# A change to a kernel

A Trainium2 kernel in raw Bass. Each change is traced through the code before it is run; then its result is given, and at the end why.

## The inputs

From the reference program:

~~~python
kernel_name = 'mk_seq_preln_d4_jaxref_r8_d32b67'
~~~

The reference program's inputs, by name, type and shape:

~~~text
L0_attn_hidden_states: float32 [2, 1024, 128]
L0_attn_w_attn: float32 [128, 384]
L0_attn_b_attn: float32 [384]
L0_attn_w_proj: float32 [128, 128]
L0_attn_b_proj: float32 [128]
L0_ffn_w_gate: int32 [384, 128]
L0_ffn_w_up: int32 [384, 128]
L0_ffn_w_down: int32 [128, 384]
L1_attn_Wq: float32 [128, 128]
L1_attn_bq: float32 [128]
L1_attn_Wk: float32 [128, 128]
L1_attn_bk: float32 [128]
L1_attn_Wv: float32 [128, 128]
L1_attn_bv: float32 [128]
L1_ffn_base_W: float32 [128, 128]
L1_ffn_base_b: float32 [128]
L1_ffn_shared_A: float32 [16, 128]
L1_ffn_shared_B: float32 [128, 16]
L1_ffn_routed_A: float32 [6, 16, 128]
L1_ffn_routed_B: float32 [6, 128, 16]
L1_ffn_router_W: float32 [6, 128]
L1_ffn_router_b: float32 [6]
L2_attn_Wq: float32 [128, 128]
L2_attn_bq: float32 [128]
L2_attn_Wk: float32 [128, 128]
L2_attn_bk: float32 [128]
L2_attn_Wv: float32 [128, 128]
L2_attn_bv: float32 [128]
L2_attn_Wo: float32 [128, 128]
L2_attn_bo: float32 [128]
L2_ffn_gate_w: float32 [128, 8]
L2_ffn_w1: float32 [8, 128, 256]
L2_ffn_b1: float32 [8, 256]
L2_ffn_w2: float32 [8, 256, 128]
L2_ffn_b2: float32 [8, 128]
L2_ffn_ln_g: float32 [8, 128]
L2_ffn_ln_b: float32 [8, 128]
L3_attn_W_qkv: float32 [128, 3072]
L3_attn_RF: float32 [16, 64, 64]
L3_attn_W_out: float32 [1024, 128]
L3_attn_b_out: float32 [128]
L3_ffn_gate_w: float32 [8, 128]
L3_ffn_w1: float32 [8, 512, 128]
L3_ffn_w2: float32 [8, 128, 512]
L3_ffn_w3: float32 [8, 512, 128]
~~~

## The kernel

This version passes the check below. Parts that the changes do not touch are left out, as marked.

~~~python
import collections
import itertools
from contextlib import ExitStack
import numpy as np
import concourse.bass as bass
from concourse import mybir
F32 = mybir.dt.float32
BF16 = mybir.dt.bfloat16
F32R = mybir.dt.float32r
I32 = mybir.dt.int32
ALU = mybir.AluOpType
ACT = mybir.ActivationFunctionType
AX = mybir.AxisListType
P = 128
B, S, D = 2, 1024, 128
T = B * S
NT = T // P
CH = 512
NC = T // CH
TPC = CH // P
LN_EPS = 1e-5
class Part:
    def __init__(self, ready, tensor=None, vector=None, scalar=None, gpsimd=None, sync=None,
                 before_norm=None, bias=None, early=True):
        self.ready, self.before_norm, self.bias, self.early = ready, before_norm or {}, bias, early
        self.tensor, self.vector, self.scalar, self.gpsimd, self.sync = tensor, vector, scalar, gpsimd, sync
class Norm:
    def __init__(self, nc, m, k, before, biased, counted):
# ... lines 29 to 34 stand in the diff
        return NC * self.k + c + 1
    def biased_value(self, c):
        return NC * self.biased + c + 1
    def split_xnT(self):
        self.split = tuple(self.m.rounded.take(name, [P, T], F32R) for name in ("x_high", "x_low"))
        self.m.splits += 1
        return self.split
    def split_value(self, c):
        return NC * self.splits_before + c + 1
# ... lines 44 to 46 left out
        return self.m.loaded[area], 16 * self.m.loads[area]
    def done(self, c):
# ... lines 49 to 61 stand in the diff
        self.counted_stats += 1
        dve.wait_ge(*self.before.ready[c])
        for t in range(c * TPC, (c + 1) * TPC):
            last = nc.vector.bn_stats(m.stats[:, t, :], m.x[:, t, :])
        last.then_inc(m.ln_var, 1)
        dve.wait_ge(m.ln_var, 2 * self.value(c) - 1)
# ... lines 68 to 80 stand in the diff
        if self.k == 0:
            pool.wait_ge(m.set_up, 2)
        for c in range(NC):
# ... lines 84 to 97 stand in the diff
        nc, m = self.nc, self.m
        if c == 0 and self.k == 0:
            pool.wait_ge(m.consts_in, 16 * (2 + len(BIASES)))
# ... lines 101 to 115 stand in the diff
            for j in range(TPC):
                last = nc.tensor.transpose(m.ps[:, self.banks[n % len(self.banks)], j * P:(j + 1) * P], m.xn[:, n * TPC + j, :], m.ident[:, :])
# ... lines 118 to 129 stand in the diff
                act.wait_ge(m.ln_xnT, self.value(n))
                nc.scalar.activation(self.split[0][:, n * CH:(n + 1) * CH], m.xnT[:, n * CH:(n + 1) * CH], ACT.Copy).then_inc(m.x_high_set, 1)
            self.copied += 1
def l0_attn(nc, m, A, sem, sb, norm):
    H, HD, PAD, GH = 16, 8, 32, 4
    G = H // GH
    UNITS = B * G
    TB = S // P
# ... lines 138 to 156 left out
    before = sb("l0a_before", [P, CH + P], BF16)
# ... lines 158 to 172 left out
    o = m.xn
    oT = numT[:, 0, :]
# ... lines 175 to 180 stand in the diff
    stack_in = [sem(f"l0a_stack_in{n}") for n in range(BUFS)]
    mrows_in = [sem(f"l0a_mrows_in{n}") for n in range(BUFS)]
# ... lines 183 to 187 left out
    x_done = m.x_done
# ... lines 189 to 194 left out
    def probs(g):
        i = g % RING
        return m.xnT[:, :].rearrange("p (h n) -> p h n", h=GH) if i == 0 else ring[:, i - 1, :, :]
# ... lines 198 to 262 left out
    BANK, FREED, EXPS = {}, {}, {}
# ... lines 264 to 521 left out
    def vector(dve, after):
# ... lines 523 to 575 left out
        def divide(u, qc):
# ... lines 577 to 579 left out
            turned = m.ps[:, BANK["turn_num", u, qc], :].rearrange("p (t h e) -> p t h e", h=GH, e=PAD)
# ... lines 581 to 584 left out
            nc.vector.tensor_tensor(o[:, t0:t0 + TPC, g * GH * HD:(g + 1) * GH * HD].rearrange("p t (h e) -> p t h e", e=HD),
                                    turned[:, :, :, 0:HD], r.unsqueeze(3).broadcast_to([P, TPC, GH, HD]), ALU.mult).then_inc(o_set, 1)
# ... lines 587 to 590 left out
        for c in range(NC):
# ... lines 592 to 594 left out
            nc.vector.tensor_tensor(xs, m.ps[:, c, :].rearrange("p (j d) -> p j d", d=D), xs, ALU.add).then_inc(x_done, 1)
# ... lines 596 to 603 left out
    return Part([(x_done, norm.done(c)) for c in range(NC)], tensor=tensor, vector=vector, scalar=scalar, gpsimd=gpsimd, sync=sync,
                before_norm={"gpsimd": set_ones}, bias="L0_attn_b_proj")
def l0_ffn(nc, m, A, sem, sb, norm):
    F = 384
    FT = F // P
# ... lines 609 to 616 left out
    w_in, w_all = norm.loads(1)
    w_set = sem("l0f_w_set")
    up_done = sem("l0f_up_done")
    sg_done, h_done = sem("l0f_sg_done"), sem("l0f_h_done")
    down_done, x_done = sem("l0f_down_done"), m.x_done
    def sync(sp):
        sp.dma_start(wi[:, :, :], A["L0_ffn_w"]).then_inc(w_in, 16)
    def widen(act):
        act.wait_ge(w_in, w_all)
        nc.scalar.activation(w_up[:, :, :], wi[:, 0:2, :], ACT.Copy).then_inc(w_set, 1)
        nc.scalar.activation(w_down[:, :], wi[:, 2, :], ACT.Copy, scale=SCALE * SCALE).then_inc(w_set, 1)
    def tensor(pe):
        def gates(c):
            norm.wait_xnT(pe, c)
            cs = slice(c * CH, (c + 1) * CH)
            for f in range(FT):
                s = c * FT + f
                if s >= 2:
                    pe.wait_ge(h_done, s - 1)
                for half in range(2):
                    out, lhsT = m.ps[:, 2 * (s % 2) + half, :], w_up[:, half, f * P:(f + 1) * P]
                    nc.tensor.matmul(out, lhsT, x_high[:, cs], start=True, stop=False)
                    nc.tensor.matmul(out, lhsT, x_low[:, cs], start=False, stop=True).then_inc(up_done, 1)
        def down(c):
            if c >= 2:
                pe.wait_ge(x_done, norm.done(c - 2))
            for f in range(FT):
                pe.wait_ge(h_done, c * FT + f + 1)
                for j in range(TPC):
                    mm = nc.tensor.matmul(m.ps[:, 4 + c % 2, j * P:(j + 1) * P], hT[:, c % 2, f, j * P:(j + 1) * P],
                                          w_down[:, f * P:(f + 1) * P], start=(f == 0 and j == 0), stop=(f == FT - 1), skip_group_check=True)
# ... lines 648 to 654 left out
    def scalar(act):
        for s in range(NC * FT):
            norm.copy_xnT(act, s // FT + 1)
            act.wait_ge(up_done, 2 * s + 1)
            nc.scalar.activation(sg[:, s % 2, :], m.ps[:, 2 * (s % 2), :], ACT.Silu, scale=SCALE).then_inc(sg_done, 1)
    def vector(dve, after):
        def add(c):
# ... lines 662 to 677 stand in the diff
    H, HD = 16, 8
    HB = NT // 2
# ... lines 680 to 684 left out
    bcol = sb("l1a_bcol", [P, 2])
    bwide = sb("l1a_bwide", [P, 2, P])
    bias = sb("l1a_bias", [P, 5, D])
# ... lines 688 to 693 left out
    w_in, w_all = norm.loads(8)
# ... lines 695 to 697 left out
    step, exps, x_done = sem("l1a_step"), sem("l1a_exps"), sem("l1a_x_done")
    ORDER = [t for half in range(2) for pos in range(2) for t in range(pos * HB + half * TPC, pos * HB + half * TPC + TPC)]
    def sync(sp):
# ... lines 701 to 703 left out
        sp.dma_start(w[:, 4, :], A["L1_attn_wkvT"][:, 1, :]).then_inc(w_in, 16)
        sp.dma_start(bcol[:, :], A["L1_attn_bcol"]).then_inc(w_in, 16)
# ... lines 706 to 716 stand in the diff
        for j in range(2):
            nc.tensor.matmul(m.ps[:, 0, j * P:(j + 1) * P], wqk[:, j, :], rope[:, :], start=True, stop=True)
# ... lines 719 to 724 stand in the diff
    def tensor(pe):
        pe.wait_ge(rot_set, 1)
        for n, t in enumerate(ORDER):
# ... lines 728 to 732 left out
            nc.tensor.matmul(m.ps[:, n % 4, 0:width], m.xnT[:, t * P:(t + 1) * P], cols, start=True, stop=True).then_inc(mm_done, 1)
    def scalar(act):
        norm.copy_xnT(act, NC - 1)
        for half in range(2):
            act.wait_ge(step, STEPS * half + 4)
            nc.scalar.activation(ex[:, :, :], sc[:, :, :], ACT.Exp, scale=SCALE).then_inc(exps, 1)
    STEPS = 11
    def vector(dve, after):
        count = [0]
        def then(ins):
            ins.then_inc(step, 1)
            count[0] += 1
            dve.wait_ge(step, count[0])
        for n, t in enumerate(ORDER):
            dve.wait_ge(mm_done, n + 1)
            dst, k, b0 = (kv0[:, t, :, :], 2, 0) if t < HB else (qkv1[:, t - HB, :, :], 3, 2)
            nc.vector.tensor_tensor(dst, m.ps[:, n % 4, 0:k * D].rearrange("p (a d) -> p a d", d=D), bias[:, b0:b0 + k, :],
                                    ALU.add).then_inc(taken, 1)
        for half in range(2):
# ... lines 752 to 762 left out
            then(nc.vector.tensor_tensor(sc[:, :, :], sc[:, :, :], mx[:, :].unsqueeze(1).broadcast_to([P, 2, TPC * H]), ALU.subtract))
            x0 = m.x[:, hs, :]
            x1 = m.x[:, HB + half * TPC:HB + (half + 1) * TPC, :]
            nc.vector.scalar_tensor_tensor(out=x0, in0=v0, scalar=0.5, in1=x0, op0=ALU.mult, op1=ALU.add).then_inc(x_done, 1)
            after(dve, half)
# ... lines 768 to 772 left out
            split = lambda a: a.rearrange("p t (h e) -> p t h e", e=HD)
            part = lambda j: prod[:, j, :].rearrange("p (t h e) -> p t h e", h=H, e=HD)
            then(nc.vector.tensor_tensor(part(0), split(v0), weight(0), ALU.mult))
            then(nc.vector.tensor_tensor(part(1), split(v1), weight(1), ALU.mult))
            then(nc.vector.tensor_tensor(prod[:, 0, :], prod[:, 0, :], prod[:, 1, :], ALU.add))
            then(nc.vector.tensor_tensor(x1, x1, tile(prod[:, 0, :]), ALU.add))
            assert count[0] == STEPS * (half + 1)
# ... lines 780 to 786 stand in the diff
    HID = (E + 1) * R
    W = HID + E
# ... lines 789 to 793 left out
    e_, sel_, wte = (sb(f"l1f_{n}", [P, NT, EP]) for n in ("e", "sel", "wte"))
    z, tot, f1 = (sb(f"l1f_{n}", [P, NT]) for n in ("z", "tot", "f1"))
# ... lines 796 to 801 stand in the diff
    y_mm, x_done = sem("l1f_y_mm"), m.x_done
    def sync(sp):
# ... lines 804 to 806 left out
    def tensor(pe):
        pe.wait_ge(w_in, w_all)
        for c in range(NC):
            norm.wait_xnT(pe, c)
            for j in range(TPC):
                t = c * TPC + j
                mm = nc.tensor.matmul(m.ps[:, c, j * W:(j + 1) * W], m.xnT[:, t * P:(t + 1) * P], wa[:, :], start=True, stop=True)
            mm.then_inc(h_mm, 1)
        norm.wait_xnT(pe, NC - 1)
        for c in range(NC + 1):
            if c < NC:
# ... lines 818 to 822 left out
                mm.then_inc(turned, 1)
            if c:
                b = c - 1
                pe.wait_ge(hT_set, b + 1)
                if b >= 2:
                    pe.wait_ge(x_done, norm.done(b - 2))
                for j in range(TPC):
                    t = b * TPC + j
                    y = m.ps[:, 6 + b % 2, j * P:(j + 1) * P]
                    nc.tensor.matmul(y, m.xnT[:, t * P:(t + 1) * P], base[:, :], start=(j == 0), stop=False, skip_group_check=True)
                    mm = nc.tensor.matmul(y, hT[:, b % 2, j * P:(j + 1) * P], wb[:, :], start=False, stop=True, skip_group_check=True)
                mm.then_inc(y_mm, 1)
    def scalar(act):
# ... lines 836 to 838 left out
        for c in range(NC):
            act.wait_ge(turned, c + 1)
            if c >= 2:
                act.wait_ge(y_mm, c - 1)
            nc.scalar.activation(hT[:, c % 2, :], m.ps[0:HID, 4 + c % 2, :], ACT.Copy).then_inc(hT_set, 1)
    STEP_D = 3 + RANK_STEPS
    def vector(dve, after):
        count = [0]
        def then(ins):
            ins.then_inc(step, 1)
            count[0] += 1
            dve.wait_ge(step, count[0])
        L = r.logits
        then(nc.vector.memset(L[:, :, E:EP], -3e38))
        dve.wait_ge(w_in, w_all)
        hview = lambda c: m.ps[:, c, 0:TPC * W].rearrange("p (j w) -> p j w", w=W)
        for c in range(NC):
            dve.wait_ge(h_mm, c + 1)
            ts = slice(c * TPC, (c + 1) * TPC)
            nc.vector.tensor_copy(h[:, ts, E * R:HID], hview(c)[:, :, E * R:HID])
            ins = nc.vector.tensor_tensor(L[:, ts, 0:E], hview(c)[:, :, HID:W], rb[:, :].unsqueeze(1).broadcast_to([P, TPC, E]), ALU.add)
# ... lines 860 to 875 left out
        for c in range(NC):
            ts = slice(c * TPC, (c + 1) * TPC)
            for j in range(TPC):
                t = c * TPC + j
                ins = nc.vector.tensor_tensor(h[:, t, 0:E * R].rearrange("p (e r) -> p e r", r=R),
# ... lines 881 to 890 left out
def l2_attn(nc, m, A, sem, sb, norm):
    H, HD = 16, 8
    G = H // 4
    PAD = 32
    TB = S // P
# ... lines 896 to 903 left out
    early = sb("l2a_early", [P, NT * D])
# ... lines 905 to 916 left out
    norm.bias_late = True
    w_in, w_all = norm.loads(6)
# ... lines 919 to 924 left out
    x_done = m.x_done
# ... lines 926 to 1053 left out
    def vector(dve, after):
# ... lines 1055 to 1062 left out
        for n in range(2 * NC):
            if n + 1 < 2 * NC:
                lower(n + 1)
            if n % 2:
# ... lines 1067 to 1069 left out
                ts = slice(c * TPC, (c + 1) * TPC)
# ... lines 1071 to 1090 left out
        def divide(t):
            dve.wait_ge(n_turned, t + 1)
            turned = m.ps[:, 5, :].rearrange("p (h e) -> p h e", e=PAD)
            nc.vector.tensor_scalar(den[:, t % 2, :], turned[:, :, HD], 1e-6, None, ALU.add).then_inc(den_set, 1)
# ... lines 1095 to 1099 left out
        def add(c):
# ... lines 1101 to 1103 left out
            nc.vector.tensor_tensor(xs, m.ps[:, 6, :].rearrange("p (j d) -> p j d", d=D), xs, ALU.add).then_inc(x_done, 1)
# ... lines 1105 to 1115 left out
    return Part([(x_done, norm.done(c)) for c in range(NC)], tensor=tensor, vector=vector, scalar=scalar, gpsimd=gpsimd, sync=sync,
                before_norm={"gpsimd": clear}, bias="L2_attn_bo", early=False)
def l2_ffn(nc, m, A, sem, sb, norm):
    E, F = 8, 256
    FT = F // P
    W1, W2, B1 = 0, F, 2 * F
    EPS = 1e-6
    STEPS = E * NC
# ... lines 1124 to 1126 left out
    w1_high, w1_low = (m.rounded.take(f"l2f_w1_{n}", [P, 2, F], F32R) for n in ("high", "low"))
# ... lines 1128 to 1130 left out
    gate = sb("l2f_gate", [P, E])
# ... lines 1132 to 1137 left out
    hT = sb("l2f_hT", [P, 2, FT, CH])
# ... lines 1139 to 1147 left out
    w_in = [sem(f"l2f_w_in{u}") for u in range(2)]
    logits, step, exps = sem("l2f_logits"), sem("l2f_step"), sem("l2f_exps")
    wte_set, turned, wteT_set, lnb_mm, lnb_added = (sem(f"l2f_{n}") for n in ("wte_set", "turned", "wteT_set", "lnb_mm", "lnb_added"))
    w1_high_set, w1_low_set, w2_summed, w2_centred, b2_set = (sem(f"l2f_{n}") for n in ("w1_high_set", "w1_low_set", "w2_summed", "w2_centred", "b2_set"))
    up_done, h_done, o_done, z_done, squared = (sem(f"l2f_{n}") for n in ("up_done", "h_done", "o_done", "z_done", "squared"))
    scales, y_set, y_done = (sem(f"l2f_{n}") for n in ("scales", "y_set", "y_done"))
    def sync(sp):
        sp.dma_start(gate[:, :], A["L2_ffn_gate_w"]).then_inc(small_in, 16)
# ... lines 1156 to 1160 left out
        sp.dma_start(b1[:, :, :], A["L2_ffn_w"][:, :, B1:B1 + FT].rearrange("e p n -> p e n")).then_inc(small_in, 16)
        for e in range(E):
            if e >= 2:
                sp.wait_ge(w1_low_set, e - 1)
                sp.wait_ge(w2_centred, e - 1)
            sp.dma_start(w[:, e % 2, :], A["L2_ffn_w"][e, :, 0:2 * F]).then_inc(w_in[e % 2], 16)
    def tensor(pe):
# ... lines 1168 to 1174 stand in the diff
            e, c = divmod(n, NC)
# ... lines 1176 to 1181 stand in the diff
                fs = slice(f * P, (f + 1) * P)
                out = m.ps[:, 2 * (n % 2) + f, :]
                nc.tensor.matmul(out, w1_high[:, e % 2, fs], x_high[:, cs], start=True, stop=False)
                nc.tensor.matmul(out, w1_high[:, e % 2, fs], x_low[:, cs], start=False, stop=False)
                nc.tensor.matmul(out, w1_low[:, e % 2, fs], x_high[:, cs], start=False, stop=True).then_inc(up_done, 1)
        def down(n):
# ... lines 1188 to 1197 left out
            for f in range(FT):
                pe.wait_ge(h_done, FT * n + f + 1)
                for j in range(TPC):
                    mm = nc.tensor.matmul(m.ps[:, 4 + n % 2, j * P:(j + 1) * P], hT[:, n % 2, f, j * P:(j + 1) * P], w2c[:, e % 2, f, :],
                                          start=False, stop=(f == FT - 1), skip_group_check=True)
            mm.then_inc(o_done, 1)
        def turn_weights():
            pe.wait_ge(wte_set, 1)
            for c in range(NC):
# ... lines 1207 to 1210 left out
                mm.then_inc(turned, 1)
# ... lines 1212 to 1229 left out
    def scalar(act):
        def round_weights(e):
            act.wait_ge(w_in[e % 2], 16 * (e // 2 + 1))
            if e >= 2:
                act.wait_ge(up_done, FT * NC * (e - 1))
            nc.scalar.activation(w1_high[:, e % 2, :], w[:, e % 2, W1:W1 + F], ACT.Copy).then_inc(w1_high_set, 1)
# ... lines 1236 to 1238 left out
        def squares(n):
# ... lines 1240 to 1244 left out
            for j in range(TPC):
                ins = nc.scalar.activation(square[:, j, :], z[:, n % 3, j, :], ACT.Square, accum_out=ss[:, n % 4, j:j + 1])
            ins.then_inc(squared, 1)
        def turn(c):
            act.wait_ge(turned, c + 1)
            nc.scalar.activation(wteT[:, c * CH:(c + 1) * CH], m.ps[0:E, 6 + c % 2, :], ACT.Copy).then_inc(wteT_set, 1)
        for n in range(STEPS):
            e, c = divmod(n, NC)
            for f in range(FT):
                act.wait_ge(up_done, FT * n + f + 1)
                if n >= 2:
                    act.wait_ge(o_done, n - 1)
                nc.scalar.activation(hT[:, n % 2, f, :], m.ps[:, 2 * (n % 2) + f, :], ACT.Gelu, bias=b1[:, e, f:f + 1]).then_inc(h_done, 1)
# ... lines 1258 to 1263 left out
            if c == 0 and e + 1 < E:
                round_weights(e + 1)
# ... lines 1266 to 1288 stand in the diff
            nc.gpsimd.tensor_scalar(ve[:, n % 4, :], ss[:, n % 4, :], 1.0 / D, EPS, ALU.mult, ALU.add).then_inc(scales, 1)
            pool.wait_ge(scales, 3 * n + 1)
# ... lines 1291 to 1295 left out
    def vector(dve, after):
        count = [0]
        def then(ins):
            ins.then_inc(step, 1)
            count[0] += 1
            dve.wait_ge(step, count[0])
        def sum_weights(e):
# ... lines 1303 to 1305 left out
            nc.vector.tensor_reduce(w2_mean[:, e % 2, :], w[:, e % 2, W2:W2 + F].rearrange("p (f d) -> p f d", d=D), AX.X, ALU.add).then_inc(w2_summed, 1)
            dve.wait_ge(w2_summed, 2 * e + 1)
            nc.vector.tensor_scalar(w2_mean[:, e % 2, :], w2_mean[:, e % 2, :], 1.0 / D, None, ALU.mult).then_inc(w2_summed, 1)
        def bias_rows():
# ... lines 1310 to 1320 left out
            nc.vector.tensor_scalar(b2[:, :], b2[:, :], b2_mean[:, 0:1], None, ALU.subtract).then_inc(b2_set, 1)
# ... lines 1322 to 1324 left out
            nc.vector.tensor_tensor(b2_low[:, :], b2[:, :], b2_high[:, :], ALU.subtract).then_inc(b2_set, 1)
# ... lines 1326 to 1331 left out
        L = r.logits
# ... lines 1333 to 1353 left out
        def add(n):
# ... lines 1355 to 1358 left out
            for j in range(TPC):
                ins = nc.vector.scalar_tensor_tensor(out=y[:, j, :], in0=z[:, n % 3, j, :], scalar=wrs[:, n % 4, j:j + 1], in1=lng[:, e, :],
                                                     op0=ALU.mult, op1=ALU.mult)
            ins.then_inc(y_set, 1)
# ... lines 1363 to 1369 left out
        for n in range(STEPS):
# ... lines 1371 to 1374 left out
            if n >= 2:
                add(n - 2)
                if n - 2 >= STEPS - NC:
                    after(dve, n - 2 - (STEPS - NC))
# ... lines 1379 to 1382 left out
                dve.wait_ge(lnb_added, NC)
            if c == 0 and e + 1 < E:
# ... lines 1385 to 1391 stand in the diff
    HEADS, DH, R = 16, 64, 64
    RT = HEADS * R // P
    TB = S // P
# ... lines 1395 to 1404 left out
    sel = m.rounded.take("l3a_sel", [P, RT, P], F32R)
# ... lines 1406 to 1413 left out
    knorm = sb("l3a_knorm", [P, B, RT, 32])
    phiq = sb("l3a_phiq", [P, 2, RT, CH])
# ... lines 1416 to 1421 stand in the diff
    k_mm = sem("l3a_k_mm")
    k_relu = sem("l3a_k_relu")
# ... lines 1424 to 1426 left out
    sel_set = knorm_set
# ... lines 1428 to 1434 left out
    N_REC = 7
# ... lines 1436 to 1438 left out
    x_done = m.x_done
    def sync(sp):
        for dst, name in ((wqk, "L3_attn_wqkT"), (rf, "L3_attn_rf"), (wv, "L3_attn_wv"), (wout, "L3_attn_wout"),
                          (sel_in, "L3_attn_sel"), (kmask, "L3_attn_kmask")):
# ... lines 1443 to 1445 left out
    def before_norm(pe):
        pe.wait_ge(w_in, w_all)
# ... lines 1448 to 1452 left out
    def tensor(pe):
# ... lines 1454 to 1517 left out
        def spread(c, r):
# ... lines 1519 to 1521 left out
            nc.tensor.matmul(m.ps[:, 3 + n % 2, :], sel[:, r, :], rn[:, c % 2, :], start=True, stop=True).then_inc(b_mm, 1)
# ... lines 1523 to 1528 left out
            if r == RT - 1:
                mm.then_inc(o_mm, 1)
# ... lines 1531 to 1541 stand in the diff
            tail = c < NC and c % (NC // B) == 0
            b = c // (NC // B)
            if c < NC:
# ... lines 1545 to 1558 left out
    def scalar(act):
        for n in range(4):
            act.wait_ge(prod, n + 1)
# ... lines 1562 to 1568 stand in the diff
            nc.vector.tensor_tensor(flat(wrf_low), m.ps[:, n, :], flat(wrf_high).bitcast(F32), ALU.subtract).then_inc(prod_low, 1)
    def scalar_main(act):
        def s_copy(b):
            act.wait_ge(s_mm, b + 1)
            for q in range(3):
                k = min(3, RT - 3 * q)
                cp = nc.scalar.activation(s_sb[:, b, 3 * q:3 * q + k, :].rearrange("p a b -> p (a b)"), m.ps[:, 4 + q, 0:k * SW], ACT.Copy)
# ... lines 1576 to 1589 left out
        def tail_copy(b, dst, n):
            act.wait_ge(tail_mm, n)
            nc.scalar.activation(dst.rearrange("p (a b) c -> p a (b c)", a=2), m.ps[:, 6:8, :], ACT.Copy).then_inc(tail_act, 1)
        act.wait_ge(sel_set, 1)
# ... lines 1594 to 1604 left out
    def vector(dve, after):
# ... lines 1606 to 1612 left out
        def reciprocals(c, step):
            done = N_REC * c
# ... lines 1615 to 1622 left out
            elif step == 5:
                dve.wait_ge(n_rec, done + 4)
                nc.vector.tensor_copy(high.bitcast(F32R), recip).then_inc(n_rec, 1)
                nc.vector.tensor_scalar(rest, recip, rows[:, 1:2], None, ALU.mult).then_inc(n_rec, 1)
            elif step == 6:
                if c >= 2:
                    dve.wait_ge(b_mm, (c - 1) * RT)
                dve.wait_ge(n_rec, done + 6)
                nc.vector.scalar_tensor_tensor(out=rn[:, c % 2, :], in0=high, scalar=rows[:, 0:1], in1=rest, op0=ALU.mult, op1=ALU.add).then_inc(n_rec, 1)
        def scale(c, r):
            n = c * RT + r
            dve.wait_ge(b_mm, n + 1)
            nc.vector.tensor_tensor(phiq[:, c % 2, r, :], m.ps[:, 3 + n % 2, :], phiq[:, c % 2, r, :], ALU.mult).then_inc(scaled, 1)
        def add(c):
            dve.wait_ge(o_mm, c + 1)
# ... lines 1638 to 1644 stand in the diff
            if c < NC and c % (NC // B) == 0:
                mask_kv(c // (NC // B))
            for r in range(RT):
                if c:
# ... lines 1649 to 1656 stand in the diff
    E, F = 8, 512
    FT = F // P
    W1, W3, W2 = 0, F, 2 * F
# ... lines 1660 to 1664 left out
    w_up = sb("l3f_w_up", [P, WBUFS, 2 * F])
    w_down = sb("l3f_w_down", [P, E, F])
    gate = sb("l3f_gate", [P, E])
# ... lines 1668 to 1671 left out
    earlier = sb("l3f_earlier", [P, P], BF16)
# ... lines 1673 to 1696 left out
    sg = sb_late("l3f_sg", [P, 2, F])
    hT = sb_late("l3f_hT", [P, 2, F])
# ... lines 1699 to 1704 stand in the diff
    logits, shifted, exps, half_added = (m.again() for _ in range(4))
    consts_set, rows_out = m.again(), m.again()
# ... lines 1707 to 1709 left out
    turned, xgT_set, up_done, sg_done, h_done, down_done, y_set = (m.again() for _ in range(7))
    back_in = [m.again() for _ in range(NC)]
    y_done = sem("l3f_y_done")
    def sync(sp):
        sp.dma_start(gate[:, :], gate_dram).then_inc(gate_in, 16)
        for e in range(E):
            sp.dma_start(w_down[:, e, :], w_dram[e, :, W2:W2 + F]).then_inc(w_in, 16)
        rows = m.token_rows.rearrange("(t p) d -> p t d", p=P)
        for c in range(NC):
            sp.wait_ge(m.ln_xn, norm.value(c))
            sp.dma_start(rows[:, c * TPC:(c + 1) * TPC, :], m.xn[:, c * TPC:(c + 1) * TPC, :]).then_inc(rows_out.sem, 16)
        sp.wait_ge(*listed(3))
        for s in range(TILES):
            which = sp.value_load(expert_i[0:1, s:s + 1], min_val=0, max_val=E - 1)
            if s >= WBUFS:
                sp.wait_ge(*up_done(2 * (s - WBUFS + 1)))
            sp.dma_start(w_up[:, s % WBUFS, :], w_dram[bass.ds(which, 1), :, 0:2 * F].rearrange("e p n -> p (e n)")).then_inc(w_up_in[s % WBUFS].sem, 16)
# ... lines 1727 to 1729 left out
        for c in range(NC):
            for half in range(2):
                ts = slice(half * NT + c * TPC, half * NT + (c + 1) * TPC)
                sp.dma_start(back[:, ts, :], rows[:, ts, :]).then_inc(back_in[c].sem, 16)
# ... lines 1734 to 1745 left out
    def gpsimd(pool):
        def gather(s):
            if s >= RING:
                pool.wait_ge(*turned(s - RING + 1))
# ... lines 1750 to 1763 left out
    def tensor(pe):
        pe.wait_ge(gate_in, gate_all)
        for t in range(NT):
            if t % TPC == 0:
                norm.wait_xnT(pe, t // TPC)
            last = nc.tensor.matmul(m.ps[:, 5, t * E:(t + 1) * E], m.xnT[:, t * P:(t + 1) * P], gate[:, :], start=True, stop=True)
        last.then_inc(logits.sem, 1)
        pe.wait_ge(*consts_set(8))
        pe.wait_ge(*marked(3))
        nc.tensor.matmul(m.ps[:, 3, 0:E], ones[:, :], chosen_sum[:, :], start=True, stop=True).then_inc(counted.sem, 1)
        ranks = m.ps[:, 4, 0:NX * E]
# ... lines 1775 to 1784 left out
        def turn(s):
# ... lines 1786 to 1788 left out
            nc.tensor.transpose(m.ps[:, 6 + s % 2, 0:P], xg[:, s % RING, :], m.ident[:, :]).then_inc(turned.sem, 1)
        def up(s):
# ... lines 1791 to 1794 left out
            for half, at in enumerate((W1, W3)):
                for f in range(FT):
                    mm = nc.tensor.matmul(m.ps[:, 2 * (s % 2) + half, f * P:(f + 1) * P], w_up[:, s % WBUFS, at + f * P:at + (f + 1) * P],
                                          xgT[:, s % 2, :], start=True, stop=True)
                mm.then_inc(up_done.sem, 1)
# ... lines 1800 to 1820 left out
    def scalar(act):
        norm.copy_xnT(act, NC - 1)
        def silu(s):
            act.wait_ge(*up_done(2 * s + 1))
# ... lines 1825 to 1828 left out
        for s in range(TILES):
            if s + 1 < TILES:
                silu(s + 1)
            if s == 1:
                act.wait_ge(*shifted(1))
                nc.scalar.activation(e1[:, :, :], d1[:, :, :], ACT.Exp, scale=-1.0).then_inc(exps.sem, 1)
                act.wait_ge(*shifted(2))
                nc.scalar.activation(e2[:, :, :], d2[:, :, :], ACT.Exp, scale=-1.0).then_inc(exps.sem, 1)
# ... lines 1837 to 1839 left out
            nc.scalar.activation(y[:, s % RING, :], m.ps[:, 4 + s % 2, 0:D], ACT.Copy).then_inc(y_set.sem, 1)
    TB = NX // 4
    def vector(dve, after):
        n = [0]
        def then(ins):
            ins.then_inc(step, 1)
            n[0] += 1
            dve.wait_ge(step, n[0])
        dve.wait_ge(*logits(1))
        L = r.logits
        then(nc.vector.tensor_copy(L[:, :, :].rearrange("p t e -> p (t e)"), m.ps[:, 5, 0:NT * E]))
        bc = lambda a: a.unsqueeze(2).broadcast_to([P, NT, E])
        def distances():
            nc.vector.tensor_tensor(d1[:, :, :], bc(r.first[:, :]), L[:, :, :], ALU.subtract).then_inc(shifted.sem, 1)
            then(nc.vector.tensor_tensor(d2[:, :, :], bc(r.second[:, :]), L[:, :, :], ALU.subtract))
            nc.vector.tensor_scalar(d2[:, :, :], d2[:, :, :], 0.0, None, ALU.max).then_inc(shifted.sem, 1)
        def masks():
            then(nc.vector.scalar_tensor_tensor(out=fac[:, :, :], in0=L[:, :, :], scalar=-1.0, in1=L[:, :, :], op0=ALU.mult, op1=ALU.max))
# ... lines 1858 to 1871 left out
        def places():
# ... lines 1873 to 1903 left out
            for q in range(4):
                ts = slice(q * TB, (q + 1) * TB)
# ... lines 1906 to 1953 left out
        for c in range(NC):
            dve.wait_ge(*back_in[c](32))
            for half, z in enumerate((z1, z2)):
                if half:
                    dve.wait_ge(*half_added(c + 1))
                for t in range(c * TPC, (c + 1) * TPC):
                    ins = nc.vector.scalar_tensor_tensor(out=m.x[:, t, :], in0=back[:, half * NT + t, :], scalar=z[:, t:t + 1], in1=m.x[:, t, :],
                                                         op0=ALU.mult, op1=ALU.add)
                ins.then_inc(y_done if half else half_added.sem, 1)
# ... lines 1963 to 1982 left out
    then(nc.vector.scalar_tensor_tensor(out=r.rest[:, :, :], in0=r.is_first[:, :, :], scalar=-3e38, in1=r.logits[:, :, :], op0=ALU.mult, op1=ALU.add))
# ... lines 1984 to 1988 left out
BIASES = ["L0_attn_b_proj", "L1_ffn_base_b", "L2_attn_bo", "L3_attn_b_out"]
# ... lines 1990 to 1998 left out
class Arena:
# ... lines 2000 to 2004 left out
    def take(self, name, shape, dt=F32):
        size = {F32: 4, F32R: 4, I32: 4, BF16: 2}[dt]
        words = (int(np.prod(shape[1:])) * size + 31) // 32 * 8
        assert self.used + words <= self.area.shape[1], (name, self.used, words)
# ... lines 2009 to 2015 left out
def program(nc, A, out, parts):
    with ExitStack() as ctx:
        def sb(name, shape, dt=F32):
            return ctx.enter_context(nc.sbuf_tensor(name, shape, dt))
# ... lines 2020 to 2022 left out
        m.ps = ctx.enter_context(nc.psum_tensor("ps", [P, 8, 512], F32))
# ... lines 2024 to 2027 left out
        m.xn = m.xn1[:, :, 0:D]
        m.xnT = sb("xnT", [P, T])
        m.ident = sb("ident", [P, P])
        m.descending = sb("descending", [P, 8])
        m.stats = sb("stats", [P, NT, 6])
# ... lines 2033 to 2038 stand in the diff
        m.ln_var, m.ln_rstd = sem("ln_var"), sem("ln_rstd")
        m.loaded, m.loads = [sem("loaded0"), sem("loaded1")], [0, 0]
        m.splits, m.x_high_set, m.x_low_set = 0, sem("x_high_set"), sem("x_low_set")
        m.biased, m.x_done = sem("biased"), sem("x_done")
        m.ln_xn, m.ln_turned, m.ln_xnT = sem("ln_xn"), sem("ln_turned"), sem("ln_xnT")
# ... lines 2044 to 2047 left out
        m.bias_of = {name: m.bias[:, n, :] for n, name in enumerate(BIASES)}
# ... lines 2049 to 2054 left out
        for k, name in enumerate(parts):
            sb = arenas[k % 2].fresh()
            norm = Norm(nc, m, k, built[-1][1] if built else start, sum(p.bias is not None for _, p in built),
                        sum(p.ready[0][0] is m.x_done for _, p in built))
# ... lines 2059 to 2077 left out
        last = built[-1][1]
        following = {id(a): b for (a, _), (b, _) in zip(built, built[1:])}
        def after(norm):
            return following[id(norm)].after if id(norm) in following else lambda dve, c: None
        block = ctx.enter_context(nc.Block())
        @block.sync
        def _(sp):
# ... lines 2085 to 2087 left out
            sp.dma_start(m.ident[:, :], A["ident"]).then_inc(m.consts_in, 16)
            sp.dma_start(m.descending[:, :], A["descending"]).then_inc(m.consts_in, 16)
            for n, name in enumerate(BIASES):
                m_bias = m.bias[:, n, :]
                sp.dma_start(m_bias, A[name].broadcast_to([P, D])).then_inc(m.consts_in, 16)
            for k, (norm, part) in enumerate(built):
                if k >= 2:
                    for c in range(NC):
                        sp.wait_ge(*built[k - 2][1].ready[c])
# ... lines 2097 to 2099 left out
            for c in range(NC):
                sp.wait_ge(*last.ready[c])
# ... lines 2102 to 2134 left out
def layouts(a):
# ... lines 2136 to 2155 left out
    before = np.where(np.tril(np.ones((P, P)), -1) > 0, -1e30, 0)
# ... lines 2157 to 2198 left out
    sel, kmask = np.zeros((P, 8, P), np.float32), np.zeros((P, 8, 32), np.float32)
# ... lines 2200 to 2223 left out
~~~

## The check

Each version is built for the chip and then run in the instruction-level simulator with its race detector on. The run must end, and the outputs must be finite and agree with the reference within bounds. A version can fail by a data race, a semaphore race, a deadlock, NaN or inf, wrong values, a read of memory that it has not written, or a refusal by the build. The simulator fills memory that was never written with NaN and refuses most reads of bytes that still belong to an earlier tile.

## Change 1, to the kernel above

~~~diff
--- before.py
+++ after.py
@@ -29,6 +29,7 @@
         self.nc, self.m, self.k, self.before, self.biased, self.counted = nc, m, k, before, biased, counted
         self.early = before.early
         self.banks, self.bias_late = (6, 7), False
+        self.lookahead, self.turn_after, self.behind_low = (3, 3, 4, 4), {0: [before.ready[NC - 1]]}, {}
         self.split, self.splits_before = None, m.splits
         self.counted_stats = self.counted_xn = self.turned = self.copied = 0
     def value(self, c):
@@ -49,13 +50,9 @@
         return NC * self.counted + c + 1
     def after(self, dve, c):
         self.statistics(dve, c)
-        if c and self.early:
-            self.normalise(dve, c - 1)
     def vector(self, dve):
         while self.counted_stats < NC:
             self.statistics(dve, self.counted_stats)
-        while self.counted_xn < NC:
-            self.normalise(dve, self.counted_xn)
     def statistics(self, dve, c):
         nc, m = self.nc, self.m
         assert c == self.counted_stats
@@ -68,13 +65,13 @@
         for t in range(c * TPC, (c + 1) * TPC):
             last = nc.vector.bn_aggr(m.meanvar[:, t, :], m.stats[:, t, :])
         last.then_inc(m.ln_var, 1)
-    def normalise(self, dve, c):
+    def scale(self, act, c):
         nc, m = self.nc, self.m
+        assert c == self.counted_xn
         self.counted_xn += 1
-        dve.wait_ge(m.ln_rstd, 2 * self.value(c))
+        act.wait_ge(m.ln_rstd, 4 * self.value(c))
         for t in range(c * TPC, (c + 1) * TPC):
-            last = nc.vector.tensor_scalar(m.xn[:, t, :], m.x[:, t, :], m.meanvar[:, t, 0:1],
-                                           m.rstd[:, t:t + 1], ALU.subtract, ALU.mult)
+            last = nc.scalar.activation(m.xn[:, t, :], m.x[:, t, :], ACT.Identity, bias=m.shift[:, t:t + 1], scale=m.rstd[:, t:t + 1])
         last.then_inc(m.ln_xn, 1)
     def gpsimd(self, pool, bias):
         nc, m = self.nc, self.m
@@ -84,14 +81,19 @@
             ts = slice(c * TPC, (c + 1) * TPC)
             pool.wait_ge(m.ln_var, 2 * self.value(c))
             nc.gpsimd.tensor_scalar(m.vareps[:, ts], m.meanvar[:, ts, 1], LN_EPS, None, ALU.add).then_inc(m.ln_rstd, 1)
-            pool.wait_ge(m.ln_rstd, 2 * self.value(c) - 1)
+            nc.gpsimd.tensor_scalar(m.shift[:, ts], m.meanvar[:, ts, 0], -1.0, None, ALU.mult).then_inc(m.ln_rstd, 1)
+            pool.wait_ge(m.ln_rstd, 4 * self.value(c) - 2)
             nc.gpsimd.tensor_tensor(m.rstd[:, ts], m.vareps[:, ts], m.power[:, ts], ALU.pow).then_inc(m.ln_rstd, 1)
+            pool.wait_ge(m.ln_rstd, 4 * self.value(c) - 1)
+            nc.gpsimd.tensor_tensor(m.shift[:, ts], m.shift[:, ts], m.rstd[:, ts], ALU.mult).then_inc(m.ln_rstd, 1)
         for c in range(NC):
             if self.split:
                 cs = slice(c * CH, (c + 1) * CH)
                 high, low = self.split
                 pool.wait_ge(m.x_high_set, self.split_value(c))
                 nc.gpsimd.tensor_tensor(low[:, cs], m.xnT[:, cs], high[:, cs].bitcast(F32), ALU.subtract).then_inc(m.x_low_set, 1)
+            if c in self.behind_low:
+                self.behind_low[c](pool)
             if bias is not None and not self.bias_late:
                 self.add_bias(pool, bias, c)
     def add_bias(self, pool, bias, c):
@@ -101,15 +103,15 @@
         xs = m.x[:, c * TPC:(c + 1) * TPC, :]
         pool.wait_ge(m.ln_xn, self.value(c))
         nc.gpsimd.tensor_tensor(xs, xs, bias.unsqueeze(1).broadcast_to([P, TPC, D]), ALU.add).then_inc(m.biased, 1)
-    def wait_xnT(self, pe, c):
+    def wait_xnT(self, pe, c, parted=True):
         nc, m = self.nc, self.m
-        if self.turned == 0:
-            pe.wait_ge(*self.before.ready[NC - 1])
-            if self.k == 0:
-                pe.wait_ge(m.set_up, 2)
-                pe.wait_ge(m.consts_in, 16 * (2 + len(BIASES)))
+        if self.turned == 0 and self.k == 0:
+            pe.wait_ge(m.set_up, 2)
+            pe.wait_ge(m.consts_in, 16 * (2 + len(BIASES)))
         while self.turned < min(c + 2, NC):
             n = self.turned
+            for over in self.turn_after.get(n, []):
+                pe.wait_ge(*over)
             pe.wait_ge(m.ln_xn, self.value(n))
             if n >= len(self.banks):
                 pe.wait_ge(m.ln_xnT, self.value(n - len(self.banks)))
@@ -118,12 +120,16 @@
             last.then_inc(m.ln_turned, 1)
             self.turned += 1
         pe.wait_ge(m.ln_xnT, self.value(c))
-        if self.split:
-            pe.wait_ge(m.x_low_set, self.split_value(c))
+        if self.split and parted:
+            self.wait_parts(pe, c)
+    def wait_parts(self, pe, c):
+        pe.wait_ge(self.m.x_low_set, self.split_value(c))
     def copy_xnT(self, act, c):
         nc, m = self.nc, self.m
         while self.copied < min(c + 1, NC):
             n = self.copied
+            while self.counted_xn < self.lookahead[n]:
+                self.scale(act, self.counted_xn)
             act.wait_ge(m.ln_turned, self.value(n))
             nc.scalar.activation(m.xnT[:, n * CH:(n + 1) * CH], m.ps[:, self.banks[n % len(self.banks)], :], ACT.Copy).then_inc(m.ln_xnT, 1)
             if self.split:
@@ -175,6 +181,7 @@
     scratch = A["scratch"]
     parts_out = [sem(f"l0a_parts_out{b}") for b in range(B)]
     w_in, w_all = norm.loads(8)
+    norm.lookahead = (2, 3, 4, 4)
     v_ones, cleared, tails_in = sem("l0a_v_ones"), sem("l0a_cleared"), sem("l0a_tails_in")
     p_mm, high_set, rest_set, mid_set, low_set = (sem(f"l0a_{n}") for n in ("p_mm", "high_set", "rest_set", "mid_set", "low_set"))
     v_mm, v_set = sem("l0a_v_mm"), sem("l0a_v_set")
@@ -662,16 +669,20 @@
             dve.wait_ge(down_done, c + 1)
             xs = m.x[:, c * TPC:(c + 1) * TPC, :]
             nc.vector.tensor_tensor(xs, m.ps[:, 4 + c % 2, :].rearrange("p (j d) -> p j d", d=D), xs, ALU.add).then_inc(x_done, 1)
-            after(dve, c)
         for c in range(NC):
             for f in range(FT):
                 s = c * FT + f
                 dve.wait_ge(up_done, 2 * s + 2)
                 dve.wait_ge(sg_done, s + 1)
                 nc.vector.tensor_tensor(hT[:, c % 2, f, :], m.ps[:, 2 * (s % 2) + 1, :], sg[:, s % 2, :], ALU.mult).then_inc(h_done, 1)
+            if c == NC - 1:
+                for k in range(c - 1):
+                    after(dve, k)
             if c:
                 add(c - 1)
+        after(dve, NC - 2)
         add(NC - 1)
+        after(dve, NC - 1)
     return Part([(x_done, norm.done(c)) for c in range(NC)], tensor=tensor, vector=vector, scalar=scalar, sync=sync,
                 before_norm={"scalar": widen})
 def l1_attn(nc, m, A, sem, sb, norm):
@@ -706,11 +717,14 @@
         sp.dma_start(bias[:, 0, :], A["L1_attn_bkv"][0:1, :].broadcast_to([P, D])).then_inc(w_in, 16)
         sp.dma_start(bias[:, 1, :], A["L1_attn_bkv"][1:2, :].broadcast_to([P, D])).then_inc(w_in, 16)
         sp.dma_start(bias[:, 4, :], A["L1_attn_bkv"][1:2, :].broadcast_to([P, D])).then_inc(w_in, 16)
-    def widen(dve):
-        dve.wait_ge(w_in, w_all)
+    norm.turn_after = {}
+    def widen(act):
+        act.wait_ge(w_in, w_all)
         for j in range(2):
-            ins = nc.vector.tensor_copy(bwide[:, j, :], bcol[:, j:j + 1].broadcast_to([P, P]))
+            ins = nc.scalar.activation(bwide[:, j, :], bcol[:, j:j + 1].broadcast_to([P, P]), ACT.Copy)
         ins.then_inc(widened, 1)
+        for c in range(2):
+            norm.scale(act, c)
     def rotate(pe):
         pe.wait_ge(w_in, w_all)
         pe.wait_ge(widened, 1)
@@ -719,6 +733,7 @@
             mm = nc.tensor.matmul(m.ps[:, 0, (2 + j) * P:(3 + j) * P], bwide[:, j, :], rope[:, :], start=True, stop=True)
         mm.then_inc(rot_mm, 1)
     def take_rotated(act):
+        widen(act)
         act.wait_ge(rot_mm, 1)
         nc.scalar.activation(w[:, 2:4, :].rearrange("p a b -> p (a b)"), m.ps[:, 0, 0:2 * P], ACT.Copy)
         nc.scalar.activation(bias[:, 2:4, :].rearrange("p a b -> p (a b)"), m.ps[:, 0, 2 * P:4 * P], ACT.Copy).then_inc(rot_set, 1)
@@ -780,7 +795,7 @@
         after(dve, 2)
         after(dve, 3)
     return Part([(x_done, 1), (x_done, 2), (step, STEPS), (step, 2 * STEPS)], tensor=tensor, vector=vector, scalar=scalar, sync=sync,
-                before_norm={"vector": widen, "tensor": rotate, "scalar": take_rotated})
+                before_norm={"tensor": rotate, "scalar": take_rotated})
 def l1_ffn(nc, m, A, sem, sb, norm):
     E, R = 6, 16
     EP = 8
@@ -796,6 +811,7 @@
     h = sb("l1f_h", [P, NT, HID])
     hT = sb("l1f_hT", [HID, 2, CH])
     w_in, w_all = norm.loads(4)
+    norm.lookahead, norm.turn_after = (2, 2, 3, 4), {}
     filled = sem("l1f_filled")
     h_mm, step, exps = sem("l1f_h_mm"), sem("l1f_step"), sem("l1f_exps")
     h_set, turned, hT_set = sem("l1f_h_set"), sem("l1f_turned"), sem("l1f_hT_set")
@@ -1168,7 +1184,7 @@
         pe.wait_ge(small_in, small_all)
         for t in range(NT):
             if t % TPC == 0:
-                norm.wait_xnT(pe, t // TPC)
+                norm.wait_xnT(pe, t // TPC, parted=False)
             mm = nc.tensor.matmul(m.ps[:, 5, t * E:(t + 1) * E], m.xnT[:, t * P:(t + 1) * P], gate[:, :], start=True, stop=True)
         mm.then_inc(logits, 1)
         def up(n):
@@ -1176,6 +1192,8 @@
             cs = slice(c * CH, (c + 1) * CH)
             if c == 0:
                 pe.wait_ge(w1_low_set, e + 1)
+            if e == 0:
+                norm.wait_parts(pe, c)
             if n >= 2:
                 pe.wait_ge(h_done, FT * (n - 1))
             for f in range(FT):
@@ -1266,23 +1284,26 @@
             if n:
                 squares(n - 1)
         squares(STEPS - 1)
+    def split_weights(pool, e):
+        pool.wait_ge(w1_high_set, e + 1)
+        if e >= 2:
+            pool.wait_ge(up_done, FT * NC * (e - 1))
+        nc.gpsimd.tensor_tensor(w1_low[:, e % 2, :], w[:, e % 2, W1:W1 + F], w1_high[:, e % 2, :].bitcast(F32), ALU.subtract).then_inc(w1_low_set, 1)
+    norm.behind_low = {0: lambda pool: split_weights(pool, 0)}
     def gpsimd(pool):
-        def split_weights(e):
-            pool.wait_ge(w1_high_set, e + 1)
-            if e >= 2:
-                pool.wait_ge(up_done, FT * NC * (e - 1))
-            nc.gpsimd.tensor_tensor(w1_low[:, e % 2, :], w[:, e % 2, W1:W1 + F], w1_high[:, e % 2, :].bitcast(F32), ALU.subtract).then_inc(w1_low_set, 1)
+        def centre_weights(e):
             pool.wait_ge(w2_summed, 2 * e + 2)
             if e >= 2:
                 pool.wait_ge(o_done, NC * (e - 1))
             for f in range(FT):
                 ins = nc.gpsimd.tensor_scalar(w2c[:, e % 2, f, :], w[:, e % 2, W2 + f * D:W2 + (f + 1) * D], w2_mean[:, e % 2, f:f + 1], None, ALU.subtract)
             ins.then_inc(w2_centred, 1)
-        split_weights(0)
+        centre_weights(0)
         for n in range(STEPS):
             e, c = divmod(n, NC)
             if c == 0 and e + 1 < E:
-                split_weights(e + 1)
+                split_weights(pool, e + 1)
+                centre_weights(e + 1)
             if n >= 4:
                 pool.wait_ge(y_set, n - 3)
             pool.wait_ge(squared, n + 1)
@@ -1385,7 +1406,8 @@
                 sum_weights(e + 1)
         for n in (STEPS - 2, STEPS - 1):
             add(n)
-            after(dve, n - (STEPS - NC))
+            if n < STEPS - 1:
+                after(dve, n - (STEPS - NC))
     return Part([(y_done, STEPS - NC + c + 1) for c in range(NC)], tensor=tensor, vector=vector, scalar=scalar, gpsimd=gpsimd, sync=sync,
                 early=False)
 def l3_attn(nc, m, A, sem, sb, norm):
@@ -1416,6 +1438,7 @@
     sel_in = phiq[:, 0, 0:2, :].rearrange("p a (b c) -> p (a b) c", c=P)
     recip, high, rest = (phik[:, n // 2, n % 2 * CH:(n % 2 + 1) * CH] for n in range(3))
     norm.banks = (7,)
+    norm.lookahead, norm.turn_after = (1, 2, 3, 4), {}
     w_in, w_all = norm.loads(8)
     prod = sem("l3a_prod")
     prod_high, prod_low = sem("l3a_prod_high"), sem("l3a_prod_low")
@@ -1531,11 +1554,11 @@
         def finish(c):
             pe.wait_ge(n_rec, N_REC * (c + 1))
             pe.wait_ge(tail_act, 2 * (c // (NC // B)) + 2)
-            if c:
-                pe.wait_ge(x_done, norm.done(c - 1))
             for r in range(RT + 1):
                 if r < RT:
                     spread(c, r)
+                if r == 1 and c:
+                    pe.wait_ge(x_done, norm.done(c - 1))
                 if r:
                     outputs(c, r - 1)
         for c in range(NC + 1):
@@ -1562,7 +1585,6 @@
             nc.scalar.activation(wrf_high[:, 4 * n:4 * n + 4, :].rearrange("p a b -> p (a b)"), m.ps[:, n, :], ACT.Copy).then_inc(prod_high, 1)
     def low_products(dve):
         dve.wait_ge(w_in, w_all)
-        nc.vector.tensor_copy(sel[:, :, :], sel_in).then_inc(sel_set, 1)
         for n in range(4):
             dve.wait_ge(prod_high, n + 1)
             flat = lambda a: a[:, 4 * n:4 * n + 4, :].rearrange("p a b -> p (a b)")
@@ -1638,7 +1660,7 @@
             dve.wait_ge(m.biased, norm.biased_value(c))
             xs = m.x[:, c * TPC:(c + 1) * TPC, :]
             nc.vector.tensor_tensor(xs, m.ps[:, 5, :].rearrange("p (j d) -> p j d", d=D), xs, ALU.add).then_inc(x_done, 1)
-            after(dve, c)
+        nc.vector.tensor_copy(sel[:, :, :], sel_in).then_inc(sel_set, 1)
         knorms(0)
         knorms(1)
         for c in range(NC + 1):
@@ -1649,8 +1671,11 @@
                     scale(c - 1, r)
                 if c < NC:
                     reciprocals(c, r)
+            if c >= 2:
+                after(dve, c - 2)
             if c:
                 add(c - 1)
+        after(dve, NC - 1)
     return Part([(x_done, norm.done(c)) for c in range(NC)], tensor=tensor, vector=vector, scalar=scalar_main, sync=sync,
                 before_norm={"tensor": before_norm, "scalar": scalar, "vector": low_products}, bias="L3_attn_b_out")
 def l3_ffn(nc, m, w_dram, gate_dram, sem, sb, sb_late, norm):
@@ -1699,6 +1724,7 @@
     y = sb_late("l3f_y", [P, RING, D])
     back = sb_late("l3f_back", [P, NX, D])
     gate_in, gate_all = norm.loads(1)
+    norm.lookahead, norm.turn_after = (3, 3, 3, 4), {}
     w_in = sem("l3f_w_in")
     w_up_in = [m.again() for _ in range(WBUFS)]
     step = sem("l3f_step")
@@ -2033,6 +2059,7 @@
         m.meanvar = sb("meanvar", [P, NT, 2])
         m.vareps = sb("vareps", [P, NT])
         m.rstd = sb("rstd", [P, NT])
+        m.shift = sb("shift", [P, NT])
         m.power = sb("power", [P, NT])
         m.bias = sb("bias", [P, len(BIASES), D])
         m.consts_in, m.x_in, m.set_up, m.out_written = sem("consts_in"), [sem(f"x_in{c}") for c in range(NC)], sem("set_up"), sem("out_written")
~~~

### Trace

1. Hunks in order.
 - Norm: adds `lookahead`, `turn_after`, `behind_low`. DVE keeps only statistics. `scale` on ACT writes `m.xn` from `m.x`, `m.shift`, `m.rstd`. `ln_rstd` now counts 4 per chunk.
 - `wait_xnT`: the fixed wait on `before.ready[NC - 1]` becomes `turn_after`. `wait_parts` is split off.
 - l0_attn: lookahead (2,3,4,4).
 - l0_ffn: `after` calls move on DVE.
 - l1_attn: `widen` moves from DVE to ACT, with `scale` 0 and 1; `turn_after = {}`.
 - l1_ffn: lookahead (2,2,3,4), `turn_after = {}`.
 - l2_ffn: `parted=False` for the gate, `wait_parts` in `up`, `split_weights(0)` moved into the norm, last `after` dropped.
 - l3_attn: lookahead (1,2,3,4), `turn_after = {}`, the `x_done` wait moves inside `finish`, the `sel` copy moves, `after` moves in front of `add`.
 - l3_ffn: lookahead (3,3,3,4), `turn_after = {}`.
 - program: `m.shift`, [P, 16] F32, 64 bytes per partition.

2. `ln_rstd` counts. With v = value(c), Pool's four instructions bring it to 4v-3, 4v-2, 4v-1, 4v. Pool waits 4v-2 before the pow (vareps and the negated mean are written), then 4v-1 before the product. ACT waits 4v. For k=0, c=0 these are 1, 2, 3, 4. For c=3 the last is 16. Counts agree. `m.shift` is written by Pool before ACT's first read.

3. Legality and value of `scale`. ACTIVATE computes func(scale * in + bias), and the Trainium skill's ScalarE page allows [128,1] pointer operands for both. x*rstd - mean*rstd equals the old result up to rounding. The broadcast Copy in `widen` reads SBUF with step 0 into F32. Both are legal.

4. Can Pool overwrite `shift` or `rstd` of chunk c while ACT still reads the previous norm's values? Pool waits `ln_var` for the new norm. DVE's `statistics` waits `before.ready[c]`, and the printed residual adds consume xn of that chunk, as in l0_ffn through `down_done`. Closed for the printed parts.

5. Deadlock by lookahead. `wait_xnT(pe, 0)` turns chunks 0 and 1. With l3_attn's (1,2,3,4) and one bank, ACT scales 0 and copies 0. PE's turn 1 needs `ln_xnT` of chunk 0 and `ln_xn` of chunk 1; ACT scales 1 next, then waits for turn 1. No cycle. With (3,3,3,4), ACT scales 0, 1, 2 and copies 0, 1, 2. PE's turn 2 follows copy 0. Turn 3 is issued in `wait_xnT(2)` and needs scale 3, which ACT does after copy 2. It advances.

6. l0_ffn into l1_attn. At c=3 DVE runs `after` 0 and 1, whose x_done values come from add(0) and add(1) in the iterations c=1 and c=2. Then add(2), `after(2)`, add(3), `after(3)`. ACT's `widen` waits for rstd of chunks 0 and 1 only; PE's `rotate` needs `widened`, incremented before those scales. `rotate` writes bank 0. Its last reader is the silu of s=10, and PE in `down(3)` has waited `h_done` 12, behind `sg_done` 12. Banks 1 and 3 are read by DVE before the same `h_done`. add(3) reads bank 5, and l1_attn writes banks 0-3, 6 and 7. No conflict, even without the ready wait.

7. l1_attn into l1_ffn. All bank 0-3 reads by DVE precede its first `after`, so `ln_xn` of chunk 0 covers them. xnT is overwritten by ACT after `ln_turned`, and the old matmuls are earlier on PE, where matmuls complete in program order. Closed.

8. l2_ffn. Gate matmuls read only xnT, so dropping the parts wait there is sound; `up` at e=0 waits `x_low_set` for each c. `split_weights(0)` on Pool waits `w1_high_set` 1. The line calling `round_weights(0)` is left out; the printed ACT copies never wait on Pool's x_low. DMA for e=2 waits `w1_low_set` 1 and `w2_centred` 1, both still supplied. No cycle is visible.

9. l2_ffn into l3_attn. Could a late read of banks 4 or 5 by the z step be overtaken? ACT's first l3_attn scale follows `squares(STEPS - 1)`, whose printed body reads z of n=31, so that z, taken from bank 5, must exist by then. Its wait line is left out, but its input requires it. PE's `ln_xn` wait carries this order.

10. l3_attn's `sel` copy. `sel_in` aliases phiq, and `act.wait_ge(sel_set, 1)` stands before the ACT section that writes phiq. DVE now reaches the copy after low_products and the statistics, none waiting on that ACT section. It stays the first increment of `knorm_set`. `spread` reads sel after an `n_rec` wait later on DVE. Closed.

11. `finish(c)`: spreads r=0 and 1 now precede the wait on `x_done` of c-1. They write banks 3 and 4, while `add` reads bank 5. `outputs(c, 0)` still comes after the wait. Closed.

12. l3_attn into l3_ffn, the last removed ready wait. DVE at c=4 executes `after(dve, c - 2)`, which is statistics(2), then `add(c - 1)`, which is add(3), then `after(dve, NC - 1)`. add(3) reads all of `m.ps[:, 5, :]`. Which wait holds the next PE write of bank 5? l3_ffn's first matmul is `nc.tensor.matmul(m.ps[:, 5, t * E:(t + 1) * E], ...)` at t=0, behind `gate_in` and `wait_xnT(pe, 0)`.

13. Following that wait with `turn_after = {}`: PE waits `ln_xn` for chunks 0 and 1, turns them into banks 6 and 7, then waits `ln_xnT` value(0). ACT issues copy 0 after scale(2), since `lookahead[0]` is 3. scale(2) needs `ln_rstd` for chunk 2, then `ln_var` for chunk 2, incremented by statistics(2). Statistics(2) precedes add(3) on DVE. Nothing in this chain comes after add(3).

14. Does another wait cover it? `finish(3)` waits `x_done` only for c=2. Turn 2 needs only chunk 2. Turn 3, the first to need chunk 3's statistics and so add(3), is issued at t=8. Matmuls t=0 to 7 write columns 0-63 of bank 5 before that. PE's own `o_mm` 4 shows that bank 5 was written, not that DVE read it. The old `pe.wait_ge(*self.before.ready[NC - 1])` supplied this order. ACT's main section of l3_attn is partly left out; no printed line there waits for the last x_done.

15. Effect: a TensorE write and a VectorE read of the same bank and quadrants with no ordering. The Trainium skill's PSUM page says these must be semaphore-guarded by bank. On a usual schedule the Pool, ACT, transpose and copy chain gives add(3) time to finish, so values may well be right, but no semaphore says so.

16. Weighing. Counts, operands and the other hand-offs close. The open fault is bank 5: add(3) of l3_attn against the gate matmuls t=0 to 7 of l3_ffn. A race detector that works from ordering reports it, while a timing overlap is less certain. The forecast is a data race, with some chance of a pass if an unprinted wait orders it.

Verdict before the run: it fails with a data race (chance of passing: 32 in 100).

### Result

The version failed with a data race.

~~~text
PsumBankConflict: PSUM bank conflict (core 0): PE WRITE(ps) and the earlier DVE READ(ps) both use PSUM bank 5, partitions 0-31, and nothing orders them: the earlier instruction is DVE instruction #1565 and engine PE is only synchronized with DVE instructions through #1564.
Prior Instruction I-11212 : DVE TensorTensor wait:S[biased]>=16 out=[dt.float32@x_set+1536:[[2048, 128], [1, 512]]] in=[dt.float32@ps_set+2560:[[4096, 128], [1, 512]], dt.float32@x_set+1536:[[2048, 128], [1, 512]]] op=AluOpType.add  update:S[x_done]++1
Current Instruction I-6375 :  PE Matmult wait:S[ln_xnT]>=29 out=[dt.float32@ps_set+2560:[[4096, 128], [1, 8]]] in=[dt.float32@arena1_set+7168:[[13200, 128], [1, 8]], dt.float32@xnT_set:[[2048, 128], [1, 128]]] start_tensor_calc=True stop_tensor_calc=True tile_size=(128, 128) tile_position=(0, 0) 
~~~

## Trying a fix

Steps 12 to 15 found this: `biased` 16 marks l3_attn's add(3) reading bank 5, and `ln_xnT` 29 = 4 * 7 + 1 marks l3_ffn's gate matmul at t=0. The order is needed at that matmul, so waiting there keeps the early transposes.

~~~diff
--- before.py
+++ after.py
@@ -1793,4 +1793,6 @@
             if t % TPC == 0:
                 norm.wait_xnT(pe, t // TPC)
+            if t == 0:
+                pe.wait_ge(*norm.before.ready[NC - 1])
             last = nc.tensor.matmul(m.ps[:, 5, t * E:(t + 1) * E], m.xnT[:, t * P:(t + 1) * P], gate[:, :], start=True, stop=True)
         last.then_inc(logits.sem, 1)
~~~

The wait is on the `x_done` increment of add(3), so every gate matmul follows its read of bank 5. add(3) needs `o_mm`, issued earlier on PE, and Pool's `biased`, so no cycle is visible. Turns 0 and 1 still run early, in banks 6 and 7, whose last tail copy `finish` awaits. The remaining risk is a later fault in l3_ffn, in left-out lines or reused semaphores, which this message hid. A pass is likely. Chance of passing: 84 in 100.

The patched version passed the check.

The run confirms that the wait at t=0 orders the bank 5 pair and that no later fault shows in the simulator; the patched version was not run on a chip. It cures the fault with the one order that was missing, and the later gate matmuls follow it on PE. It gives up overlap of the gate matmuls t=0 to 7 with `add(3)`; the early transposes of chunks 0 and 1 stay. Turn 2, issued at t=4 on PE, now also follows `add(3)`.

## Why change 1 failed

Rule, from the message and the Trainium skill's PSUM page: accesses by two engines to one bank and quadrant need a semaphore order, whatever the columns. Before the change, `pe.wait_ge(*self.before.ready[NC - 1])` in `wait_xnT` gave it; `norm.turn_after = {}` in l3_ffn removes it.

On a chip the hazard is real: the page says an overlap raises `PSUM_COLLISION` and returns wrong reads. Whether the two overlap in time there is not run.

The trace in hindsight. Steps 12 to 14 decided it: the bank 5 pair, the `lookahead` chain ending at statistics(2), and chunk 3 first needed at t=8. The failing run settles step 14's doubt about an unprinted ACT wait: none ordered the pair. Steps 4, 8 and 9 leaned on left-out lines; the patched version, which keeps those hand-offs, shows no fault there in the simulator. Step 15's view that the add usually has time to finish was a guess, not run. The trace named no second fault, and the passing run shows none.

To carry over. When a wait for the previous part's last chunk is replaced by per-chunk waits, list each PSUM bank that the old part's late instructions, such as its last add, still access, and check that the new part's first access to that bank from another engine depends on the old access's own increment, or on that of an instruction ordered after it.
